# A change to a kernel

A Trainium2 kernel in Tile. Each change is traced through the code before it is run; then its result is given, and at the end why.

## The kernel

This version passes the check below.

~~~python
from contextlib import ExitStack
import concourse.bass as bass
import concourse.tile as tile
from concourse import mybir
from concourse.masks import make_identity
from concourse._compat import with_exitstack
F32 = mybir.dt.float32
I32 = mybir.dt.int32
AF = mybir.ActivationFunctionType
ALU = mybir.AluOpType
AX = mybir.AxisListType
PSUM = bass.MemoryType.PSUM
@with_exitstack
def kernel_body(
    ctx: ExitStack,
    tc: tile.TileContext,
    x: bass.AP,
    codes: bass.AP,
    stream: bass.AP,
    Wq: bass.AP,
    Wk: bass.AP,
    Wv: bass.AP,
    Wp: bass.AP,
    bp: bass.AP,
    cW1: bass.AP,
    cb1: bass.AP,
    cW2: bass.AP,
    cb2: bass.AP,
    mW1: bass.AP,
    mb1: bass.AP,
    mW2: bass.AP,
    mb2: bass.AP,
    W_down: bass.AP,
    b_down: bass.AP,
    W_up: bass.AP,
    b_up: bass.AP,
    ln_w: bass.AP,
    ln_b: bass.AP,
    out: bass.AP,
):
    nc = tc.nc
    B, T, V = x.shape
    HID = cW1.shape[1]
    E, _, BN = W_down.shape
    P = 128
    NT = T // P
    NV = V // P
    NH = HID // P
    HB = NH // 4
    NB = BN // P
    SCALE = float(V) ** -0.5
    EPS = 1e-5
    const = ctx.enter_context(tc.tile_pool(name="const", bufs=1))
    wpool = ctx.enter_context(tc.tile_pool(name="weights", bufs=12))
    apool = ctx.enter_context(tc.tile_pool(name="acts", bufs=10))
    xpool = ctx.enter_context(tc.tile_pool(name="xin", bufs=4))
    rpool = ctx.enter_context(tc.tile_pool(name="rows", bufs=6))
    hpool = ctx.enter_context(tc.tile_pool(name="hid", bufs=3))
    small = ctx.enter_context(tc.tile_pool(name="small", bufs=4))
    ps_acc = ctx.enter_context(tc.tile_pool(name="ps_acc", bufs=4, space=PSUM))
    ps_mm = ctx.enter_context(tc.tile_pool(name="ps_mm", bufs=4, space=PSUM))
    def act(name):
        return apool.tile([P, 4, 512], F32, tag="act", name=name)
    def acc_bank(name):
        return ps_acc.tile([P, 512], F32, tag="acc", name=name)
    def mm_bank(name):
        return ps_mm.tile([P, 512], F32, tag="mm", name=name)
    def weight(eng, src, name):
        w = wpool.tile([P, 4, 512], F32, tag="w", name=name)
        eng.dma_start(out=w, in_=src.rearrange("(c p) n -> p c n", p=P))
        return w
    def load_x(b, what):
        rows = []
        for t in range(NT):
            xn = xpool.tile([P, V], F32, tag="x", name=f"x{what}_{b}_{t}")
            nc.sync.dma_start(out=xn, in_=x[b, t * P : (t + 1) * P, :])
            rows.append(xn)
        return rows
    evacs = [0]
    def evacuate(dst, src):
        evacs[0] += 1
        if evacs[0] % 2:
            nc.vector.tensor_copy(dst, src)
        else:
            nc.scalar.copy(dst, src)
    ident = const.tile([P, P], F32, name="ident")
    make_identity(nc, ident)
    x_rows = load_x(0, "a")
    wq = weight(nc.scalar, Wq, "wq")
    wk = weight(nc.scalar, Wk, "wk")
    wv = weight(nc.scalar, Wv, "wv")
    wp = weight(nc.scalar, Wp, "wp")
    bias_src = (bp, cb1, cb2, mb1, mb2)
    counts = [v.shape[0] // P for v in bias_src]
    nbias = sum(counts)
    bias_rows = const.tile([nbias, P], F32, name="bias_rows")
    at = 0
    for v, n in zip(bias_src, counts):
        nc.scalar.dma_start(
            out=bias_rows[at : at + n, :], in_=v.rearrange("(c p) -> c p", p=P)
        )
        at += n
    bias_ps = mm_bank("bias_ps")
    nc.tensor.transpose(bias_ps[:, :nbias], bias_rows, ident[:nbias, :nbias])
    bias = const.tile([P, nbias], F32, name="bias")
    nc.vector.tensor_copy(bias, bias_ps[:, :nbias])
    starts = [sum(counts[:i]) for i in range(len(counts))]
    bp_c, cb1_c, cb2_c, mb1_c, mb2_c = (
        bias[:, s : s + n] for s, n in zip(starts, counts)
    )
    pos_i = const.tile([P, NV], I32, name="pos_i")
    nc.gpsimd.iota(pos_i, pattern=[[P, NV]], base=0, channel_multiplier=1)
    pos = const.tile([P, NV], F32, name="pos")
    nc.vector.tensor_copy(pos, pos_i)
    code_i = const.tile([P, B], I32, name="code_i")
    nc.scalar.dma_start(out=code_i, in_=codes.partition_broadcast(P))
    code = const.tile([P, B], F32, name="code")
    nc.vector.tensor_copy(code, code_i)
    target = const.tile([P, B, NV], F32, name="target")
    for b in range(B):
        nc.vector.tensor_scalar(target[:, b, :], pos, code[:, b : b + 1], None, ALU.is_equal)
        nc.vector.tensor_add(target[:, b, :], target[:, b, :], cb2_c)
    str_i = const.tile([P, B], I32, name="str_i")
    nc.scalar.dma_start(out=str_i, in_=stream.partition_broadcast(P))
    ex = const.tile([P, B], F32, name="ex")
    nc.vector.tensor_copy(ex, str_i)
    wrap = const.tile([P, B], F32, name="wrap")
    nc.vector.tensor_scalar(wrap, ex, 0.0, float(E), ALU.is_lt, ALU.mult)
    nc.vector.tensor_add(ex, ex, wrap)
    nc.vector.tensor_scalar(ex, ex, 0.0, float(E - 1), ALU.max, ALU.min)
    ex_v = const.tile([P, B], F32, name="ex_v")
    nc.vector.tensor_scalar(ex_v, ex, float(V), None, ALU.mult)
    ex_bn = const.tile([P, B], F32, name="ex_bn")
    nc.vector.tensor_scalar(ex_bn, ex, float(BN), None, ALU.mult)
    idx_e = const.tile([P, B], I32, name="idx_e")
    nc.vector.tensor_copy(idx_e, ex)
    idx_d = const.tile([P, B, NV], I32, name="idx_d")
    idx_u = const.tile([P, B, NB], I32, name="idx_u")
    for b in range(B):
        nc.vector.tensor_scalar(idx_d[:, b, :], pos, ex_v[:, b : b + 1], None, ALU.add)
        nc.vector.tensor_scalar(idx_u[:, b, :], pos[:, :NB], ex_bn[:, b : b + 1], None, ALU.add)
    eps = const.tile([P, 1], F32, name="eps")
    nc.vector.memset(eps, EPS)
    c1, c2 = [], []
    for j in range(HB):
        cols = slice(j * 512, (j + 1) * 512)
        c1.append([weight(nc.gpsimd, cW1[:, cols], f"c1_{j}")])
        c2.append(weight(nc.gpsimd, cW2[cols, :], f"c2_{j}"))
    def project(w, src, dst):
        for d in range(NV):
            ps = acc_bank("proj")
            for c in range(NV):
                nc.tensor.matmul(
                    ps,
                    lhsT=w[:, c, d * P : (d + 1) * P],
                    rhs=src[:, c, :],
                    start=(c == 0),
                    stop=(c == NV - 1),
                )
            evacuate(dst[:, d, :], ps)
    def qkv(b, rows):
        xT = act(f"xT_{b}")
        for d in range(NV):
            ps = mm_bank("xT_ps")
            for t in range(NT):
                nc.tensor.transpose(
                    ps[:, t * P : (t + 1) * P], rows[t][:, d * P : (d + 1) * P], ident
                )
            evacuate(xT[:, d, :], ps)
        q = act(f"q_{b}")
        project(wq, xT, q)
        k = act(f"k_{b}")
        project(wk, xT, k)
        v = act(f"v_{b}")
        for t in range(NT):
            ps = acc_bank("v_ps")
            for c in range(NV):
                nc.tensor.matmul(
                    ps,
                    lhsT=xT[:, c, t * P : (t + 1) * P],
                    rhs=wv[:, c, :],
                    start=(c == 0),
                    stop=(c == NV - 1),
                )
            evacuate(v[:, t, :], ps)
        return q, k, v
    def softmax(b, q, k):
        rows = []
        for t in range(NT):
            ps = mm_bank("scores")
            for c in range(NV):
                nc.tensor.matmul(
                    ps,
                    lhsT=q[:, c, t * P : (t + 1) * P],
                    rhs=k[:, c, :],
                    start=(c == 0),
                    stop=(c == NV - 1),
                )
            top = small.tile([P, 1], F32, name="top")
            nc.vector.tensor_reduce(top, ps, AX.X, ALU.max)
            low = small.tile([P, 1], F32, name="low")
            nc.vector.tensor_scalar(low, top, -SCALE, None, ALU.mult)
            p = rpool.tile([P, T], F32, tag="row", name=f"p_{b}_{t}")
            total = small.tile([P, 1], F32, name="total")
            nc.scalar.activation(p, ps, AF.Exp, bias=low, scale=SCALE, accum_out=total)
            inv = small.tile([P, 1], F32, name="inv")
            nc.vector.reciprocal(inv, total)
            nc.vector.tensor_scalar(p, p, inv, None, ALU.mult)
            rows.append(p)
        return rows
    def attend(b, rows, v):
        pT = act(f"pT_{b}")
        for s in range(NT):
            ps = mm_bank("pT_ps")
            for t in range(NT):
                nc.tensor.transpose(
                    ps[:, t * P : (t + 1) * P], rows[t][:, s * P : (s + 1) * P], ident
                )
            evacuate(pT[:, s, :], ps)
        pre = act(f"pre_{b}")
        project(v, pT, pre)
        attn = act(f"attn_{b}")
        for d in range(NV):
            ps = acc_bank("attn_ps")
            for c in range(NV):
                nc.tensor.matmul(
                    ps,
                    lhsT=wp[:, c, d * P : (d + 1) * P],
                    rhs=pre[:, c, :],
                    start=(c == 0),
                    stop=(c == NV - 1),
                )
            nc.vector.tensor_scalar(attn[:, d, :], ps, bp_c[:, d : d + 1], None, ALU.add)
        return attn
    attn = []
    q, k, v = qkv(0, x_rows)
    for b in range(B):
        if b + 1 < B:
            x_rows = load_x(b + 1, "a")
        p_rows = softmax(b, q, k)
        v_b = v
        if b + 1 < B:
            q, k, v = qkv(b + 1, x_rows)
        attn.append(attend(b, p_rows, v_b))
    def hidden(w1, cb, srcs, b, h, name):
        ps = mm_bank(f"{name}_ps")
        j, r = divmod(h, 4)
        steps = [(w, s, c) for w, s in zip(w1[j], srcs) for c in range(NV)]
        for i, (w, s, c) in enumerate(steps):
            nc.tensor.matmul(
                ps,
                lhsT=w[:, c, r * P : (r + 1) * P],
                rhs=s[:, c, :],
                start=(i == 0),
                stop=(i == len(steps) - 1),
            )
        hT = hpool.tile([P, T], F32, tag="h", name=f"{name}_{b}_{h}")
        nc.scalar.activation(hT, ps, AF.Gelu, bias=cb[:, h : h + 1])
        return hT
    def gather_out(accs, w2, h, hT, stop):
        j, r = divmod(h, 4)
        for d in range(NV):
            nc.tensor.matmul(
                accs[d],
                lhsT=w2[j][:, r, d * P : (d + 1) * P],
                rhs=hT,
                start=(h == 0),
                stop=stop and h == NH - 1,
            )
    cms = []
    steps = [(b, h) for b in range(B) for h in range(NH)]
    ahead = hidden(c1, cb1_c, (attn[0],), 0, 0, "c")
    for i, (b, h) in enumerate(steps):
        hT = ahead
        if i + 1 < len(steps):
            nb, nh = steps[i + 1]
            ahead = hidden(c1, cb1_c, (attn[nb],), nb, nh, "c")
        if h == 0:
            accs = [acc_bank(f"cacc_{d}") for d in range(NV)]
        gather_out(accs, c2, h, hT, True)
        if h == NH - 1:
            cms_b = act(f"cms_{b}")
            for d in range(NV):
                nc.vector.tensor_scalar(
                    cms_b[:, d, :], accs[d], target[:, b, d : d + 1], None, ALU.add
                )
            cms.append(cms_b)
    m1, m2 = [], []
    for j in range(HB):
        cols = slice(j * 512, (j + 1) * 512)
        m1.append(
            [
                weight(nc.gpsimd, mW1[:V, cols], f"m1a_{j}"),
                weight(nc.gpsimd, mW1[V:, cols], f"m1b_{j}"),
            ]
        )
        m2.append(weight(nc.gpsimd, mW2[cols, :], f"m2_{j}"))
    wd_rows = W_down.rearrange("e h k -> (e h) k")
    wu_rows = W_up.rearrange("e k h -> (e k) h")
    bd_rows = b_down.rearrange("e (k o) -> (e k) o", o=1)
    def gathered(dst, rows, idx):
        nc.gpsimd.indirect_dma_start(
            out=dst,
            out_offset=None,
            in_=rows,
            in_offset=bass.IndirectOffsetOnAxis(ap=idx, axis=0),
        )
    def load_adapter(b):
        w = act(f"adw_{b}").rearrange("p c n -> p (c n)")
        wd = w[:, : NV * BN].rearrange("p (c n) -> p c n", c=NV)
        wu = w[:, NV * BN : NV * BN + NB * V].rearrange("p (c n) -> p c n", c=NB)
        bd = small.tile([P, NB], F32, name="bd")
        for c in range(NV):
            gathered(wd[:, c, :], wd_rows, idx_d[:, b, c : c + 1])
        for c in range(NB):
            gathered(wu[:, c, :], wu_rows, idx_u[:, b, c : c + 1])
            gathered(bd[:, c : c + 1], bd_rows, idx_u[:, b, c : c + 1])
        aff = act(f"aff_{b}")
        for i, rows in enumerate((b_up, ln_w, ln_b)):
            gathered(aff[:, i, :], rows, idx_e[:, b : b + 1])
        return wd, wu, bd, aff
    def down(b, y, wd, bd):
        g = act(f"g_{b}")
        for n in range(NB):
            ps = mm_bank("down_ps")
            for c in range(NV):
                nc.tensor.matmul(
                    ps,
                    lhsT=wd[:, c, n * P : (n + 1) * P],
                    rhs=y[:, c, :],
                    start=(c == 0),
                    stop=(c == NV - 1),
                )
            nc.scalar.activation(g[:, n, :], ps, AF.Gelu, bias=bd[:, n : n + 1])
        return g
    def up(b, t, y, g, wu, aff, mv):
        tok = slice(t * P, (t + 1) * P)
        ps = mm_bank("up_ps")
        for n in range(NB):
            nc.tensor.matmul(ps, lhsT=g[:, n, tok], rhs=wu[:, n, :], start=(n == 0), stop=False)
        for c in range(NV):
            nc.tensor.matmul(
                ps[:, c * P : (c + 1) * P],
                lhsT=y[:, c, tok],
                rhs=ident,
                start=False,
                stop=(c == NV - 1),
            )
        h = rpool.tile([P, V], F32, tag="row", name=f"res_{b}_{t}")
        nc.vector.tensor_add(h, ps, aff[:, 0, :])
        stats = small.tile([P, 6], F32, name="stats")
        nc.vector.bn_stats(stats, h)
        nc.vector.bn_aggr(mv[:, t, :], stats)
        return h
    def normalise(b, rows, aff, mv):
        rstd = small.tile([P, NT], F32, name="rstd")
        nc.scalar.activation(rstd, mv[:, :, 1], AF.Sqrt, bias=eps)
        nc.vector.reciprocal(rstd, rstd)
        for t in range(NT):
            h = rows[t]
            nc.vector.tensor_scalar(
                h, h, mv[:, t, 0:1], rstd[:, t : t + 1], ALU.subtract, ALU.mult
            )
            nc.vector.tensor_mul(h, h, aff[:, 1, :])
            nc.vector.tensor_add(h, h, aff[:, 2, :])
            nc.sync.dma_start(out=out[b, t * P : (t + 1) * P, :], in_=h)
    def adapter(b, y, wd, wu, bd, aff):
        g = down(b, y, wd, bd)
        yield
        mv = small.tile([P, NT, 2], F32, name="mv")
        rows = []
        for t in range(NT):
            rows.append(up(b, t, y, g, wu, aff, mv))
            yield
        normalise(b, rows, aff, mv)
    pending = iter(())
    ahead = hidden(m1, mb1_c, (attn[0], cms[0]), 0, 0, "m")
    for i, (b, h) in enumerate(steps):
        hT = ahead
        if i + 1 < len(steps):
            nb, nh = steps[i + 1]
            ahead = hidden(m1, mb1_c, (attn[nb], cms[nb]), nb, nh, "m")
        next(pending, None)
        if h == 0:
            accs = [acc_bank(f"macc_{d}") for d in range(NV)]
            x_rows = load_x(b, "m")
        gather_out(accs, m2, h, hT, False)
        if h == 8:
            ad = load_adapter(b)
        if h == NH - 1:
            y = cms[b]
            for d in range(NV):
                for t in range(NT):
                    nc.tensor.matmul(
                        accs[d][:, t * P : (t + 1) * P],
                        lhsT=x_rows[t][:, d * P : (d + 1) * P],
                        rhs=ident,
                        start=False,
                        stop=(t == NT - 1),
                    )
                nc.vector.scalar_tensor_tensor(
                    y[:, d, :], accs[d], mb2_c[:, d : d + 1], y[:, d, :], ALU.add, ALU.add
                )
                nc.vector.tensor_scalar(y[:, d, :], y[:, d, :], 0.0, 1.0, ALU.max, ALU.min)
            pending = adapter(b, y, *ad)
    for _ in pending:
        pass
_INS = [
    "x",
    "itok_B_17_1546",
    "itok_B_1_2",
    "L0_cond_Wq",
    "L0_cond_Wk",
    "L0_cond_Wv",
    "L0_cond_Wp",
    "L0_cond_bp",
    "L0_cond_cW1",
    "L0_cond_cb1",
    "L0_cond_cW2",
    "L0_cond_cb2",
    "L0_cond_mW1",
    "L0_cond_mb1",
    "L0_cond_mW2",
    "L0_cond_mb2",
    "L1_cond_W_down",
    "L1_cond_b_down",
    "L1_cond_W_up",
    "L1_cond_b_up",
    "L1_cond_ln_w",
    "L1_cond_ln_b",
]
def kernel(**inputs):
    import numpy as np
    import concourse.bacc as bacc
    from concourse.bass_utils import run_bass_kernel_spmd
    nc = bacc.Bacc("TRN2", target_bir_lowering=False, num_devices=1)
    arrays, args = {}, []
    for name in _INS:
        a = np.ascontiguousarray(inputs[name])
        arrays[f"in_{name}"] = a
        args.append(
            nc.dram_tensor(
                f"in_{name}", a.shape, mybir.dt.from_np(a.dtype), kind="ExternalInput"
            ).ap()
        )
    out = nc.dram_tensor("out_0", tuple(inputs["x"].shape), F32, kind="ExternalOutput").ap()
    with tile.TileContext(nc) as tc:
        kernel_body(tc, *args, out)
    r = run_bass_kernel_spmd(nc, [arrays], core_ids=[0])
    return r.results[0]["out_0"]
~~~

## The check

Each version is built for the chip and then run in the instruction-level simulator with its race detector on. The run must end, and the outputs must be finite and agree with the reference within bounds. A version can fail by a data race, a semaphore race, a deadlock, NaN or inf, wrong values, a read of memory that it has not written, or a refusal by the build. The simulator fills memory that was never written with NaN and refuses most reads of bytes that still belong to an earlier tile. Tile gives a tile its slot at its first write; tiles of one tag take their slots in the order in which the code first writes them, while other ready work may be reordered; a deadlock over slots is found when the kernel is built.

## Change 1, to the kernel above

~~~diff
--- before.py
+++ after.py
@@ -53,8 +53,8 @@
     const = ctx.enter_context(tc.tile_pool(name="const", bufs=1))
     wpool = ctx.enter_context(tc.tile_pool(name="weights", bufs=12))
     apool = ctx.enter_context(tc.tile_pool(name="acts", bufs=10))
-    xpool = ctx.enter_context(tc.tile_pool(name="xin", bufs=4))
-    rpool = ctx.enter_context(tc.tile_pool(name="rows", bufs=6))
+    xpool = ctx.enter_context(tc.tile_pool(name="xin", bufs=6))
+    rpool = ctx.enter_context(tc.tile_pool(name="rows", bufs=5))
     hpool = ctx.enter_context(tc.tile_pool(name="hid", bufs=3))
     small = ctx.enter_context(tc.tile_pool(name="small", bufs=4))
     ps_acc = ctx.enter_context(tc.tile_pool(name="ps_acc", bufs=4, space=PSUM))
@@ -85,18 +85,43 @@
             nc.scalar.copy(dst, src)
     ident = const.tile([P, P], F32, name="ident")
     make_identity(nc, ident)
+    wq = weight(nc.sync, Wq, "wq")
+    wk = weight(nc.scalar, Wk, "wk")
     x_rows = load_x(0, "a")
-    wq = weight(nc.scalar, Wq, "wq")
-    wk = weight(nc.scalar, Wk, "wk")
     wv = weight(nc.scalar, Wv, "wv")
-    wp = weight(nc.scalar, Wp, "wp")
+    wp = weight(nc.sync, Wp, "wp")
+    def transposed(w, name):
+        wT = act(name)
+        for d in range(NV):
+            ps = mm_bank("wT_ps")
+            for c in range(NV):
+                nc.tensor.transpose(
+                    ps[:, c * P : (c + 1) * P], w[:, c, d * P : (d + 1) * P], ident
+                )
+            evacuate(wT[:, d, :], ps)
+        return wT
+    def product(aT, b, out):
+        for i in range(NV):
+            ps = acc_bank("prod_ps")
+            for c in range(NV):
+                nc.tensor.matmul(
+                    ps,
+                    lhsT=aT[:, c, i * P : (i + 1) * P],
+                    rhs=b[:, c, :],
+                    start=(c == 0),
+                    stop=(c == NV - 1),
+                )
+            evacuate(out[:, i, :], ps)
+        return out
+    w_qk = product(transposed(wq, "wqT"), transposed(wk, "wkT"), wq)
+    w_vp = product(transposed(wv, "wvT"), wp, wv)
     bias_src = (bp, cb1, cb2, mb1, mb2)
     counts = [v.shape[0] // P for v in bias_src]
     nbias = sum(counts)
     bias_rows = const.tile([nbias, P], F32, name="bias_rows")
     at = 0
     for v, n in zip(bias_src, counts):
-        nc.scalar.dma_start(
+        nc.gpsimd.dma_start(
             out=bias_rows[at : at + n, :], in_=v.rearrange("(c p) -> c p", p=P)
         )
         at += n
@@ -113,7 +138,7 @@
     pos = const.tile([P, NV], F32, name="pos")
     nc.vector.tensor_copy(pos, pos_i)
     code_i = const.tile([P, B], I32, name="code_i")
-    nc.scalar.dma_start(out=code_i, in_=codes.partition_broadcast(P))
+    nc.gpsimd.dma_start(out=code_i, in_=codes.partition_broadcast(P))
     code = const.tile([P, B], F32, name="code")
     nc.vector.tensor_copy(code, code_i)
     target = const.tile([P, B, NV], F32, name="target")
@@ -121,7 +146,7 @@
         nc.vector.tensor_scalar(target[:, b, :], pos, code[:, b : b + 1], None, ALU.is_equal)
         nc.vector.tensor_add(target[:, b, :], target[:, b, :], cb2_c)
     str_i = const.tile([P, B], I32, name="str_i")
-    nc.scalar.dma_start(out=str_i, in_=stream.partition_broadcast(P))
+    nc.gpsimd.dma_start(out=str_i, in_=stream.partition_broadcast(P))
     ex = const.tile([P, B], F32, name="ex")
     nc.vector.tensor_copy(ex, str_i)
     wrap = const.tile([P, B], F32, name="wrap")
@@ -158,7 +183,7 @@
                     stop=(c == NV - 1),
                 )
             evacuate(dst[:, d, :], ps)
-    def qkv(b, rows):
+    def transposed_x(b, rows):
         xT = act(f"xT_{b}")
         for d in range(NV):
             ps = mm_bank("xT_ps")
@@ -167,23 +192,11 @@
                     ps[:, t * P : (t + 1) * P], rows[t][:, d * P : (d + 1) * P], ident
                 )
             evacuate(xT[:, d, :], ps)
-        q = act(f"q_{b}")
-        project(wq, xT, q)
-        k = act(f"k_{b}")
-        project(wk, xT, k)
-        v = act(f"v_{b}")
-        for t in range(NT):
-            ps = acc_bank("v_ps")
-            for c in range(NV):
-                nc.tensor.matmul(
-                    ps,
-                    lhsT=xT[:, c, t * P : (t + 1) * P],
-                    rhs=wv[:, c, :],
-                    start=(c == 0),
-                    stop=(c == NV - 1),
-                )
-            evacuate(v[:, t, :], ps)
-        return q, k, v
+        return xT
+    def queries(b, xT):
+        u = act(f"u_{b}")
+        project(w_qk, xT, u)
+        return u
     def softmax(b, q, k):
         rows = []
         for t in range(NT):
@@ -208,7 +221,7 @@
             nc.vector.tensor_scalar(p, p, inv, None, ALU.mult)
             rows.append(p)
         return rows
-    def attend(b, rows, v):
+    def attend(b, rows, x_rows):
         pT = act(f"pT_{b}")
         for s in range(NT):
             ps = mm_bank("pT_ps")
@@ -217,31 +230,43 @@
                     ps[:, t * P : (t + 1) * P], rows[t][:, s * P : (s + 1) * P], ident
                 )
             evacuate(pT[:, s, :], ps)
-        pre = act(f"pre_{b}")
-        project(v, pT, pre)
+        mix = act(f"mix_{b}")
+        for d in range(NV):
+            ps = acc_bank("mix_ps")
+            for s in range(NT):
+                nc.tensor.matmul(
+                    ps,
+                    lhsT=x_rows[s][:, d * P : (d + 1) * P],
+                    rhs=pT[:, s, :],
+                    start=(s == 0),
+                    stop=(s == NT - 1),
+                )
+            evacuate(mix[:, d, :], ps)
         attn = act(f"attn_{b}")
         for d in range(NV):
             ps = acc_bank("attn_ps")
             for c in range(NV):
                 nc.tensor.matmul(
                     ps,
-                    lhsT=wp[:, c, d * P : (d + 1) * P],
-                    rhs=pre[:, c, :],
+                    lhsT=w_vp[:, c, d * P : (d + 1) * P],
+                    rhs=mix[:, c, :],
                     start=(c == 0),
                     stop=(c == NV - 1),
                 )
             nc.vector.tensor_scalar(attn[:, d, :], ps, bp_c[:, d : d + 1], None, ALU.add)
         return attn
     attn = []
-    q, k, v = qkv(0, x_rows)
+    xT = transposed_x(0, x_rows)
+    u = queries(0, xT)
     for b in range(B):
+        rows_b = x_rows
         if b + 1 < B:
             x_rows = load_x(b + 1, "a")
-        p_rows = softmax(b, q, k)
-        v_b = v
+        p_rows = softmax(b, u, xT)
         if b + 1 < B:
-            q, k, v = qkv(b + 1, x_rows)
-        attn.append(attend(b, p_rows, v_b))
+            xT = transposed_x(b + 1, x_rows)
+            u = queries(b + 1, xT)
+        attn.append(attend(b, p_rows, rows_b))
     def hidden(w1, cb, srcs, b, h, name):
         ps = mm_bank(f"{name}_ps")
         j, r = divmod(h, 4)
~~~

### Trace

1. The hunks, in order.
- `xpool` (tag "x") goes from 4 to 6 slots; `rpool` (tag "row") from 6 to 5.
- `wq` and `wp` load on `nc.sync`, `x_rows` loads after `wk`; new `transposed` (tag "act", PSUM tag "mm") and `product` (PSUM tag "acc"); `w_qk` is written into `wq`, `w_vp` into `wv`.
- The bias, `code_i` and `str_i` DMAs move from `nc.scalar` to `nc.gpsimd`.
- `qkv` becomes `transposed_x` and `queries`; k and v are gone.
- `attend` takes `x_rows`, builds `mix`, multiplies by `w_vp`.
- The main loop keeps `rows_b = x_rows` for `attend(b)`, and calls `load_x(b + 1)` and `transposed_x(b + 1, x_rows)` before it.

2. Shapes. The input sizes are not printed. The code fixes them: `weight` tiles are `[P, 4, 512]` and `wq` holds Wq, so V = 512, NV = 4. `project` writes a whole 512-column bank with `rhs=src[:, c, :]`, and `hT` is `[P, T]` filled from a `[P, 512]` bank, so T = 512, NT = 4. B is not printed. The name `seqx_r4` and the loops over `b + 1 < B` point to several rows; the passing code's 10 "act" slots hold B attn tiles plus B cms tiles plus adapter tiles, which fits B = 4.

3. Is the algebra right? `transposed(w)` gives `wT[p, d, c*P+q] = W[c*P+q, d*P+p]`, so Wᵀ with the column index on partitions. `product(aT, b)` gives `out[i*P+p, n] = Σ_k aT[k, i*P+p]·b[k, n]`. For `w_qk` that is Σ_k Wq[i,k]·Wk[n,k] = Wq·Wkᵀ. `project(w_qk, xT, u)` gives uᵀ with u = x·Wq·Wkᵀ, and `softmax(b, u, xT)` contracts `lhsT=u`, `rhs=xT` to u·xᵀ = q·kᵀ. `w_vp` = Wv·Wp. `mix[d, t] = Σ_s x[s, d]·p[t, s]`, and `attn` = (p·x·Wv·Wp)ᵀ + bp. The values agree up to fp32 rounding order.

4. Does writing `w_qk` into `wq` destroy an input? `product` reads only `wqT` and `wkT`; `wq` is read only by the transposes, all traced before the first `evacuate(out[:, i, :], ps)`. For `w_vp`, the reads are `wvT` and `wp`, the output is `wv`. Tile orders each overwrite after the reads of that tile. All four chunks i = 0..3 are rewritten, so no stale part remains.

5. The moved DMAs. `bias_rows` is F32 from F32 vectors and `code_i`, `str_i` are I32 copies with a broadcast source, SBUF destinations only. The Trainium skill, "DMA: Bandwidth & Descriptors", allows a repeated source and ties only transposes to the SP and ACT queues. Nothing here transposes, so GpSimd is a legal issuer.

6. Space. Tag "x" tiles are 512 × 4 = 2048 B per partition: +2 slots, and "row" −1 slot, net +2048 B. Total: weights 12 × 8192 = 98304, acts 10 × 8192 = 81920, x 6 × 2048 = 12288, rows 5 × 2048 = 10240, hid 3 × 2048 = 6144, sum 208896 B, before 206848 B. The limit of about 208 KiB is about 212,800 B, leaving about 3,900 B for `const` (ident 512 B, bias_rows 512 B, many small tiles) and `small`. The exact padding and sizes of those cannot be formed here, so a refusal for space stays possible but is not shown.

7. Is 5 enough for tag "row"? `softmax` holds 4 p tiles until `attend(b)` transposes them; `softmax(b+1)` follows `attend(b)` in the code. `adapter` holds 4 `res` tiles until `normalise`. Four live at most, five slots: closed.

8. Tag "act" in the attention loop. At worst xT_b, u_b, xT_{b+1}, u_{b+1}, pT, mix, attn_b and up to 3 earlier attn tiles: with a next row present b ≤ 2, so 2 earlier ones, 9 tiles, and xT_b, u_b free after `softmax(b)`. Ten slots suffice. PSUM tags keep 4 slots each and each bank is evacuated right after its group.

9. Tag "x": does the new lifetime fit 6 slots? In the passing code `rows` were last read in `qkv`, so x_b freed before x_{b+1} was needed. Now x_b has a later reader: `lhsT=x_rows[s][:, d * P : (d + 1) * P]` in the `mix` loop of `attend(b)`, for every s and every d. Trip b = 0: xa_0_0..3 take slots 0–3. `load_x(1, "a")` writes xa_1_0 and xa_1_1 into slots 4 and 5; xa_1_2 and xa_1_3 wait for a release of an xa_0 tile. That release comes after the `mix_0` matmuls with d = 3.

10. What do the `mix_0` matmuls need? They read `pT[:, s, :]` of `pT_0`, tag "act". In code order the "act" tiles are first written as xT_0, u_0, xT_1, u_1, pT_0, mix_0, attn_0, since `xT = transposed_x(b + 1, x_rows)` and `u = queries(b + 1, xT)` stand before `attn.append(attend(b, p_rows, rows_b))`. Tiles of one tag are first written in code order, so pT_0 gets its first write after xT_1 and u_1.

11. What does xT_1's first write need? `evacuate(xT[:, 0, :], ps)` reads a bank filled by transposes of `rows[t]` for t = 0..3, so it needs xa_1_2 and xa_1_3. Can the scheduler run `attend(0)` ahead instead? The work would be ready as data, but pT_0 may not be first written before xT_1. The same holds on tag "mm": `pT_ps` comes after the `xT_ps` banks of row 1; with 4 slots, four `xT_ps` banks can be opened with t = 0, 1 and none can finish. The cycle: xa_1_2 waits on xa_0 release, which waits on mix_0 matmuls, which wait on pT_0, which waits on xT_1, which waits on xa_1_2. Eight "x" tiles must be live at once and six slots exist. It occurs whenever B ≥ 2.

12. Remaining places. The "m" loads hold 4 x tiles per row, freed at h = NH − 1 before the next row needs them, fine with 6. Weight tag "w" still holds `wq` and `wv` through attention, while `wk` and `wp` free earlier than before. Every new tile (`wqT`, `wkT`, `wvT`, `u`, `mix`) is written in all four chunks before its reads.

13. Weighing. The arithmetic, engines and written bytes hold. A space refusal is only possible, with about 3,900 B of margin for small tiles that took no more room than before. The slot cycle of step 11 on tag "x" is certain on every schedule once there is a second row, and such a cycle is found when the kernel is built. The forecast is a deadlock at xa_1_2.

Verdict before the run: it deadlocks (chance of passing: 6 in 100).

### Result

The version deadlocked.

~~~text
DeadlockException: Deadlock detected!
Tile xa_1_2_349 (needed by I-350, InstDMACopy from kernel.py::76) is waiting for a slot of tag 'x' of pool 'xin' (bufs=6); all of that tag's slots are held by xa_0_0_91, xa_0_1_93, xa_0_2_95, xa_0_3_97, xa_1_0_345, xa_1_1_347.
Tile m2_0_1803 (needed by I-1804, InstDMACopy from kernel.py::70) is waiting for a slot of tag 'w' of pool 'weights' (bufs=12); all of that tag's slots are held by c1_0_279, c1_1_283, c1_2_287, c1_3_291, c2_0_281, c2_1_285, c2_2_289, c2_3_293, m1a_0_1799, m1b_0_1801, wq_87, wv_99.
Tile pT_ps_464 (needed by I-465, InstMatmult from kernel.py::229) is waiting for a slot of tag 'mm' of pool 'ps_mm' (bufs=4); all of that tag's slots are held by xT_ps_414, xT_ps_420, xT_ps_426, xT_ps_432.
If the tiles on a line above must be live at the same time, raise bufs= for their tag or give some of them another tag.
  line 472, in kernel: with tile.TileContext(nc) as tc:
~~~

## Trying a fix

Steps 9 to 11 found this fault. `xa_1_2` waits while `xa_0_0` to `xa_0_3`, `xa_1_0` and `xa_1_1` hold the 6 slots of "x"; `pT_ps` waits behind four `xT_ps` banks. Two live rows need space outside "x"; "act" has some.

~~~diff
--- before.py
+++ after.py
@@ -54,5 +54,5 @@
     wpool = ctx.enter_context(tc.tile_pool(name="weights", bufs=12))
     apool = ctx.enter_context(tc.tile_pool(name="acts", bufs=10))
-    xpool = ctx.enter_context(tc.tile_pool(name="xin", bufs=6))
+    xpool = ctx.enter_context(tc.tile_pool(name="xin", bufs=5))
     rpool = ctx.enter_context(tc.tile_pool(name="rows", bufs=5))
     hpool = ctx.enter_context(tc.tile_pool(name="hid", bufs=3))
@@ -72,6 +72,10 @@
     def load_x(b, what):
         rows = []
+        xa = act(f"xa_{b}") if what == "a" else None
         for t in range(NT):
-            xn = xpool.tile([P, V], F32, tag="x", name=f"x{what}_{b}_{t}")
+            if xa is None:
+                xn = xpool.tile([P, V], F32, tag="x", name=f"x{what}_{b}_{t}")
+            else:
+                xn = xa[:, t, :]
             nc.sync.dma_start(out=xn, in_=x[b, t * P : (t + 1) * P, :])
             rows.append(xn)
~~~

Each attention row becomes one "act" tile. With B = 4 the peak in code order is 9 of 10: attn_0, attn_1, xa_2, xa_3, xT_3, u_3, pT_2, mix_2, attn_2. The "m" loads need 4 of 5 "x" slots. The listed pools total 206848 B, as in the passing kernel. A larger B or a numerical fault hidden by the deadlock remains possible, but the algebra holds, so a pass is likely. Chance of passing: 88 in 100.

The patched version passed the check.

The run confirms that the deadlock is gone and the values agree; the patched version was not run on a chip. The patch cures the fault and keeps the early load of row b + 1. It gives up one "x" slot of the change, and an attention row now frees as one tile. "Two live rows need space outside "x"" is too strong: eight "x" slots would hold them if other pools made room. The count of 9 is also not the peak: `attn_2` is first written after all of `mix_2`, when `pT_2` and `xa_2` have no reader left, so the attention loop holds at most 8 "act" tiles in code order. With B = 4 the peak comes later, at `load_adapter(0)`: four attn tiles, four cms tiles, `adw_0` and `aff_0` take all 10 slots, as in the passing kernel. The smaller `bufs` was not tested alone.

## Why change 1 failed

The deciding rule comes from the code and Tile's slot order: a tag needs as many slots as tiles must live together, here 4 + 4 = 8 against 6.

In the passing kernel the transposes in `qkv` were the last readers of a row, and they stood before the next `load_x(b + 1, "a")`, so 4 slots served. The wait on tag "w" is a consequence: `wq` stays held until the last `queries` and `wv` until the last `attend`.

On a chip. The build stops while the instructions are being ordered, so no program exists and nothing reaches a chip.

The trace in hindsight. Step 11 decided it, on the lifetime found in step 9.

Step 2 inferred V = T = 512 from tile shapes and guessed B = 4; the message confirms four tiles per row and a second row, but not B. Step 6 could not form the sizes of `const` and `small`. The patched version has 206848 B in the five large pools, the passing kernel's total, so its pass does not settle whether the 208896 B of change 1 would fit. It keeps the 5 "row" slots, which agrees with step 7, and its pass supports the algebra of steps 3 and 4.

To carry over. When a change adds a later reader to loaded tiles while the next trip's load and its consumers stand earlier in the code, count the tiles of that tag live across both trips and compare with `bufs`.
